# A change to a kernel

A Trainium2 kernel in Tile for eight cores. Each change is traced through the code before it is run; then its result is given, and at the end why.

## The inputs

The reference program's inputs, by name, type and shape, before any split over the cores:

~~~text
x: bfloat16 [16, 256, 256]
ctx_1024: bfloat16 [16, 120, 256]
g_xattn: bfloat16 [1]
g_ffn: bfloat16 [1]
L0_xattn_pe: bfloat16 [512, 64]
L0_xattn_W_in: bfloat16 [256, 256]
L0_xattn_b_in: bfloat16 [256]
L0_xattn_g_ln: bfloat16 [256]
L0_xattn_beta_ln: bfloat16 [256]
L0_xattn_Wp1: bfloat16 [64, 320]
L0_xattn_bp1: bfloat16 [320]
L0_xattn_Wp2: bfloat16 [320, 256]
L0_xattn_bp2: bfloat16 [256]
L0_xattn_a: bfloat16 [1]
L0_xattn_g1: bfloat16 [256]
L0_xattn_be1: bfloat16 [256]
L0_xattn_W1a: bfloat16 [256, 512]
L0_xattn_b1a: bfloat16 [512]
L0_xattn_W1b: bfloat16 [512, 256]
L0_xattn_b1b: bfloat16 [256]
L0_xattn_g2: bfloat16 [256]
L0_xattn_be2: bfloat16 [256]
L0_xattn_W2a: bfloat16 [256, 512]
L0_xattn_b2a: bfloat16 [512]
L0_xattn_W2b: bfloat16 [512, 256]
L0_xattn_b2b: bfloat16 [256]
L0_ffn_Wm: bfloat16 [256, 256]
L0_ffn_bm: bfloat16 [256]
L0_ffn_expert_emb: bfloat16 [32, 16]
L0_ffn_W1: bfloat16 [16, 32, 128]
L0_ffn_b1: bfloat16 [16, 128]
L0_ffn_W2: bfloat16 [16, 128, 32]
L0_ffn_b2: bfloat16 [16, 32]
L0_ffn_Wo: bfloat16 [256, 256]
L0_ffn_bo: bfloat16 [256]
~~~

## The kernel

This version passes the check below.

~~~python
import ml_dtypes
import numpy as np
import concourse.bass as bass
import concourse.tile as tile
from concourse import mybir
FP = mybir.dt.float32
BF = mybir.dt.bfloat16
ALU = mybir.AluOpType
ACT = mybir.ActivationFunctionType
AX = mybir.AxisListType
EPS = 1e-5
S = 120
U = 182
UH = 91
def input_shard_spec():
    return {
        "x": (None, ("core_a", "core_b", "hbm"), None),
        "ctx_1024": (("core_a", "core_b", "hbm"), None, None),
    }
def _tables():
    i128 = np.eye(128, dtype=np.float32)
    j120 = np.zeros((128, 120), np.float32)
    for s in range(120):
        j120[s, 119 - s] = 1.0
    red = np.tile(np.eye(32, dtype=np.float32), (4, 1))
    band = np.zeros((128, 2, 32), np.float32)
    for u in range(U):
        for l in range(32):
            if 0 <= u - 2 * l < S:
                band[u % UH, u // UH, l] = 1.0
    rmask = np.zeros((128, 4), np.float32)
    for p in range(128):
        rmask[p, p // 32] = 1.0
    mask8 = np.zeros((128, 8), np.float32)
    sel_a = np.zeros((128, 128), np.float32)
    for p in range(128):
        rr, s, e, hg = p // 64, (p // 32) % 2, (p // 2) % 16, p % 2
        mask8[p, s * 4 + 2 * rr + hg] = 1.0
        sel_a[e, p] = 1.0
    sel_b = np.zeros((128, 128), np.float32)
    gmask = np.zeros((128, 2, 4), np.float32)
    for p in range(128):
        sel_b[p // 8, p] = 1.0
        gmask[p, p % 2, (p // 2) % 4] = 1.0
    redt = np.zeros((128, 128), np.float32)
    for d in range(32):
        redt[d, d::32] = 1.0
    parts = dict(I128=i128, J120=j120, RED=red, BAND=band.reshape(128, 64), RM=rmask, M8=mask8,
                 SA=sel_a, SB=sel_b, GM=gmask.reshape(128, 8), REDT=redt)
    offs, o = {}, 0
    for k, v in parts.items():
        offs[k] = (o, v.shape[1])
        o += v.shape[1]
    cst = np.concatenate(list(parts.values()), axis=1).astype(ml_dtypes.bfloat16)
    tt = np.zeros((8, UH, 4), np.float32)
    for r in range(8):
        for u in range(U):
            t = 64 * r - 119 + u
            tt[r, u % UH, u // UH] = max(t, 0)
            tt[r, u % UH, 2 + u // UH] = 0.5 if t >= 0 else 0.0
    return cst, offs, tt
def kernel(tc, ins, outs):
    nc = tc.nc
    out = outs[0]
    I = {k.replace("L0_", ""): v[tuple(slice(None) for _ in v.shape)] for k, v in ins.items()}
    cst_np, offs, tt_np = _tables()
    cst_d = nc.inline_tensor(cst_np, name="cst_tab")
    tt_d = nc.inline_tensor(tt_np, name="t_tab")
    one_d = nc.inline_tensor(np.ones((1, 4096), ml_dtypes.bfloat16), name="one_tab")
    hank_d = nc.dram_tensor("hank", [U, 256], BF)
    gate_a = [nc.dram_tensor(f"gate_a{i}", [128, 256], BF) for i in range(2)]
    gate_b = [nc.dram_tensor(f"gate_b{i}", [128, 256], BF) for i in range(2)]
    pid = nc.partition_id()
    V, A, G_, PE = nc.vector, nc.scalar, nc.gpsimd, nc.tensor
    with (
        tc.sbuf_pool(name="c", bufs=1) as cp,
        tc.sbuf_pool(name="w", bufs=2) as wp,
        tc.psum_pool(name="ps", bufs=1) as pp,
    ):
        ORDERED = {mybir.EngineType.PE, mybir.EngineType.Activation, mybir.EngineType.DVE}
        manual = tc.manual_schedule(engines=ORDERED | {mybir.EngineType.SP, mybir.EngineType.Pool})
        manual.__enter__()
        def big(name, dt=FP, cols=1024):
            return pp.tile([128, cols], dt, name=name, tag="big", bufs=2)
        def sm(name, dt=FP, cols=512, tag="sm"):
            return pp.tile([128, cols], dt, name=name, tag=tag, bufs=2 if tag == "sm" else 1)
        def T(shape, dt, name, **kw):
            return cp.tile(shape, dt, name=name, **kw)
        def W(shape, dt, name, tag=None, **kw):
            return wp.tile(shape, dt, name=name, tag=tag or name, **kw)
        ncst = cst_np.shape[1]
        cst = T([128, ncst], BF, "cst")
        nc.sync.dma_start(out=cst[:], in_=cst_d[:])
        C = {k: cst[:, o : o + n] for k, (o, n) in offs.items()}
        I128, J120, RED = C["I128"], C["J120"], C["RED"]
        BAND = C["BAND"].rearrange("p (a l) -> p a l", a=2)
        pe_sb = T([128, 4, 64], BF, "pe_sb")
        A.dma_start(out=pe_sb[:], in_=I["xattn_pe"].rearrange("(n p) d -> p n d", p=128))
        wp1 = T([65, 320], BF, "wp1")
        G_.dma_start(out=wp1[:64], in_=I["xattn_Wp1"])
        G_.dma_start(out=wp1[64:65], in_=I["xattn_bp1"].unsqueeze(0))
        ctx = T([S, 2, 256], BF, "ctx")
        nc.sync.dma_start(out=ctx[:], in_=I["ctx_1024"].rearrange("b s c -> s b c"))
        w_in = T([128, 2, 256], BF, "w_in")
        A.dma_start(out=w_in[:], in_=I["xattn_W_in"].rearrange("(k p) c -> p k c", p=128))
        rows = T([1, 1536], BF, "rows")
        pos = [0]
        def row(name, n, eng):
            r = rows[:, pos[0] : pos[0] + n]
            pos[0] += n
            eng.dma_start(out=r, in_=I[name].unsqueeze(0))
            return r
        b_in = row("xattn_b_in", 256, A)
        wp2 = T([128, 3, 256], BF, "wp2")
        G_.dma_start(out=wp2[:, 0:2, :], in_=I["xattn_Wp2"][0:256].rearrange("(n p) c -> p n c", p=128))
        a_bc = T([128, 1], BF, "a_bc")
        nc.sync.dma_start(out=a_bc[:], in_=I["xattn_a"].unsqueeze(0).to_broadcast([128, 1]))
        tt = T([UH, 4], FP, "tt")
        nc.sync.dma_start(out=tt[:], in_=tt_d[bass.ds(pid, 1)].squeeze(0))
        nc.sync.dma_start(out=wp2[:64, 2, :], in_=I["xattn_Wp2"][256:320])
        bp2 = row("xattn_bp2", 256, nc.sync)
        x_sb = T([128, 4, 256], BF, "x_sb")
        xv = I["x"].rearrange("b l c -> (b l) c").rearrange("(n p) c -> p n c", p=128)
        G_.dma_start(out=x_sb[:], in_=xv)
        g_bc = T([UH, 256], BF, "g_bc")
        A.dma_start(out=g_bc[:], in_=I["xattn_g_ln"].unsqueeze(0).to_broadcast([UH, 256]))
        def wload(name, k, n, eng):
            t = T([128, k, n], BF, name)
            eng.dma_start(out=t[:], in_=I[name].rearrange("(k p) c -> p k c", p=128))
            return t
        w1a = wload("xattn_W1a", 2, 512, G_)
        cols = T([128, 5, 2], BF, "cols")
        cn = {}
        def col(i, n, eng=nc.sync):
            eng.dma_start(
                out=cols[:, i, :], in_=I[n].rearrange("(k p) -> p k", p=128), allow_slow_non_contiguous=True
            )
            cn[n] = cols[:, i, :]
        bmT = T([32, 8], BF, "bmT")
        G_.dma_start(out=bmT[:], in_=I["ffn_bm"].rearrange("(h d) -> d h", d=32), allow_slow_non_contiguous=True)
        emb = T([32, 16], BF, "emb")
        G_.dma_start(out=emb[:], in_=I["ffn_expert_emb"])
        bn = T([16, 160], BF, "bn")
        G_.dma_start(out=bn[:, 0:128], in_=I["ffn_b1"])
        G_.dma_start(out=bn[:, 128:160], in_=I["ffn_b2"])
        col(4, "ffn_bm", G_)
        col(2, "xattn_g2", G_)
        col(3, "xattn_be2", G_)
        def bcast(name, eng, p=128, n=256):
            t = T([p, n], BF, name + "_bc")
            eng.dma_start(out=t[:], in_=I[name].unsqueeze(0).to_broadcast([p, n]))
            return t
        col(0, "xattn_g1")
        col(1, "xattn_be1")
        b1a = row("xattn_b1a", 512, nc.sync)
        bt4 = T([128, 64], BF, "bt4")
        for ci in range(4):
            nc.sync.dma_start(
                out=bt4[32 * ci : 32 * ci + 32, :],
                in_=I["xattn_beta_ln"][64 * ci : 64 * ci + 64].unsqueeze(0).to_broadcast([32, 64]),
            )
        w1b = wload("xattn_W1b", 4, 256, A)
        b1b_bc = bcast("xattn_b1b", nc.sync)
        b2b_bc = bcast("xattn_b2b", nc.sync)
        gx = bcast("g_xattn", nc.sync, n=1)
        gf = bcast("g_ffn", nc.sync, n=1)
        w2a = wload("xattn_W2a", 2, 512, nc.sync)
        b2a = row("xattn_b2a", 512, nc.sync)
        peT = T([65, 640], BF, "peT")
        V.memset(peT[0:64, 0:128], 0.0)
        V.memset(peT[64:65, :], 1.0)
        ones = T([128, 256], BF, "ones")
        V.memset(ones[:], 1.0)
        twos = T([1, 128], BF, "twos")
        V.memset(twos[:], 2.0)
        mhalf = T([128, 4], FP, "mhalf")
        V.memset(mhalf[:], -0.5)
        zmine = T([128, 512], BF, "zmine")
        V.memset(zmine[96:128, :], 0.0)
        def rstd(dst, var, n, p=128, mul=1.0, eps=EPS, tag=""):
            t = W([128, 4], FP, f"ve{tag}")
            V.tensor_scalar(out=t[:p, :n], in0=var, scalar1=mul, scalar2=eps, op0=ALU.mult, op1=ALU.add)
            G_.tensor_tensor(out=dst, in0=t[:p, :n], in1=mhalf[:p, :n], op=ALU.pow)
        def stats(src_of, n, p=128, tag=""):
            st = W([128, 4, 6], FP, f"st{tag}")
            mv = W([128, 4, 2], FP, f"mv{tag}")
            for t in range(n):
                V.bn_stats(out=st[:p, t, :], in_=src_of(t))
            for t in range(n):
                V.bn_aggr(out=mv[:p, t, :], in_=st[:p, t, :])
            return mv
        fbf = {n: T([128, 512], BF, n + "bf") for n in ("f1", "f2")}
        for t in fbf.values():
            G_.memset(t[:], 0.0)
        def fold(w, g, be, b, name, tag="sm"):
            wf = T([128, 2, 512], BF, name + "f")
            bp = sm(name + "bp", tag=tag)
            for k in range(2):
                V.tensor_scalar(out=wf[:, k, :], in0=w[:, k, :], scalar1=g[:, k : k + 1], scalar2=None, op0=ALU.mult)
                PE.matmul(bp[:1, :], lhsT=be[:, k : k + 1], rhs=w[:, k, :], start=(k == 0), stop=False)
            PE.matmul(bp[:1, :], lhsT=ones[0:1, 0:1], rhs=b, start=False, stop=True)
            bf = fbf[name]
            A.copy(out=bf[0:1, :], in_=bp[:1, :])
            return wf, bf
        pt = sm("pt", BF)
        for n in range(4):
            PE.transpose(out=pt[:64, 128 * n : 128 * n + 128], in_=pe_sb[:, n, :], identity=I128)
        V.tensor_copy(out=peT[0:64, 128:640], in_=pt[:64, 0:512])
        ctxT = T([128, 2, 2, S], BF, "ctxT")
        tp = sm("tp", BF, 480)
        tpv = tp[:].rearrange("p (b k s) -> p b k s", b=2, k=2)
        for b in range(2):
            for k in range(2):
                PE.transpose(out=tpv[:, b, k, :], in_=ctx[:, b, 128 * k : 128 * k + 128], identity=J120[:S, :])
        A.copy(out=ctxT[:], in_=tpv)
        stx = T([128, 4, 6], FP, "stx")
        mvx = T([128, 4, 2], FP, "mvx")
        hv = big("hv")
        hT = W([128, 3, U], BF, "hT", tag="h10", bufs=1)
        hth = W([128, 3, U], BF, "hth", tag="h11", bufs=1)
        hvs = [hv[:, 0:U], hv[:, 256 : 256 + U], hv[:, 512 : 512 + U]]
        for m in range(3):
            mm = 128 if m < 2 else 64
            PE.matmul(
                hvs[m][:mm], lhsT=wp1[:, 128 * m : 128 * m + mm], rhs=peT[:, bass.ds(pid * 64 + 9, U)],
                start=True, stop=True,
            )
        for m in range(3):
            mm = 128 if m < 2 else 64
            A.activation(out=hth[:mm, m, :], in_=hvs[m][:mm], func=ACT.Tanh, scale=0.5)
            V.scalar_tensor_tensor(
                out=hT[:mm, m, :], in0=hth[:mm, m, :], scalar=1.0, in1=hvs[m][:mm], op0=ALU.add, op1=ALU.mult
            )
            for t in ((0,), (1,), (2, 3))[m]:
                V.bn_stats(out=stx[:, t, :], in_=x_sb[:, t, :])
        for t in range(4):
            V.bn_aggr(out=mvx[:, t, :], in_=stx[:, t, :])
        ea = T([128, 1], FP, "ea")
        A.activation(out=ea[:], in_=a_bc[:], func=ACT.Exp)
        win = T([UH, 2], FP, "win")
        V.tensor_scalar(out=win[:], in0=tt[:, 0:2], scalar1=ea[:UH], scalar2=-1.0, op0=ALU.mult, op1=ALU.mult)
        A.activation(out=win[:], in_=win[:], func=ACT.Exp)
        V.tensor_tensor(out=win[:], in0=win[:], in1=tt[:, 2:4], op=ALU.mult)
        zp = sm("zp")
        zv = zp[:S].rearrange("p (b c) -> p b c", b=2)
        for b in range(2):
            for k in range(2):
                PE.matmul(zv[:, b, :], lhsT=ctxT[:, b, k, :], rhs=w_in[:, k, :], start=(k == 0), stop=False)
            PE.matmul(zv[:, b, :], lhsT=ones[0:1, :S], rhs=b_in, start=False, stop=True)
        x1 = T([128, 4, 256], FP, "x1")
        xr = x1
        xc = T([128, 4, 256], BF, "xc")
        rs1 = T([128, 4], FP, "rs1")
        rs2 = T([128, 4], FP, "rs2")
        rstd(rs2[:], mvx[:, :, 1], 4, mul=1.0 + EPS, eps=EPS * EPS)
        mvz = stats(lambda b: zv[:, b, :], 2, p=S)
        rsz = W([128, 4], FP, "rs")
        rstd(rsz[:S, :2], mvz[:S, :2, 1], 2, p=S)
        rstd(rs1[:], mvx[:, :, 1], 4)
        wh = W([UH, 2, 256], BF, "wh", tag="xT0", bufs=1)
        whg = W([UH, 2, 256], BF, "whg", tag="xT1", bufs=1)
        hp2 = sm("hp2")
        for a in range(2):
            o = hp2[:UH, 256 * a : 256 * a + 256]
            for m in range(3):
                mm = 128 if m < 2 else 64
                PE.matmul(o, lhsT=hT[:mm, m, UH * a : UH * a + UH], rhs=wp2[:mm, m, :], start=(m == 0), stop=False)
            PE.matmul(o, lhsT=twos[:, :UH], rhs=bp2, start=False, stop=True)
        for a in range(2):
            o = hp2[:UH, 256 * a : 256 * a + 256]
            V.scalar_tensor_tensor(
                out=whg[:, a, :], in0=o, scalar=win[:, a : a + 1], in1=g_bc[:], op0=ALU.mult, op1=ALU.mult
            )
            nc.sync.dma_start(out=hank_d[UH * a : UH * a + UH, :], in_=whg[:, a, :])
        for b in range(2):
            V.tensor_scalar(
                out=zmine[:S, 256 * b : 256 * b + 256], in0=zv[:, b, :], scalar1=mvz[:S, b, 0:1],
                scalar2=rsz[:S, b : b + 1], op0=ALU.subtract, op1=ALU.mult,
            )
        for a in range(2):
            A.activation(
                out=wh[:, a, :], in_=hp2[:UH, 256 * a : 256 * a + 256], func=ACT.Copy, scale=win[:, a : a + 1]
            )
        w1af, b1af = fold(w1a, cn["xattn_g1"], cn["xattn_be1"], b1a, "f1")
        zn = T([128, 8, 512], BF, "zn", tag="mk", bufs=5)
        with tc.collective(replica_groups=[list(range(8))], shared_outs=[zn[:]], sems=1) as cc:
            (recv,) = cc.sems
            cc.remote_dma_broadcast_einops(zn[:], zmine[:], remote_sem=recv, repeat="R p f -> S p R f")
            cc.wait_inc(recv, 16, acquire=[zn[:]])
        znv = zn[:].rearrange("p r (j c) -> p (r j) c", j=2)
        hk = T([S, 32, 256], BF, "hk", tag="A", bufs=1)
        for q in range(2):
            nc.sync.dma_start(
                out=hk[:, 16 * q : 16 * q + 16, :],
                in_=bass.AP(hank_d, 32 * q * 256, [[256, S], [512, 16], [1, 256]]),
            )
        hb = sm("hb", FP, 64)
        for ci in range(4):
            for a in range(2):
                PE.matmul(
                    hb[32 * ci : 32 * ci + 32, :], lhsT=BAND[:UH, a, :], rhs=wh[:, a, 64 * ci : 64 * ci + 64],
                    start=(a == 0), stop=(a == 1),
                )
        Hb = T([128, 64], FP, "Hb")
        w2b = wload("xattn_W2b", 4, 256, nc.sync)
        wm = wload("ffn_Wm", 2, 256, nc.sync)
        W1r = T([64, 16, 128], BF, "W1r")
        for r in range(2):
            nc.sync.dma_start(out=W1r[32 * r : 32 * r + 32], in_=I["ffn_W1"].rearrange("e d i -> d e i"))
        W2r = T([128, 4, 4, 32], BF, "W2r")
        for ej in range(4):
            nc.sync.dma_start(out=W2r[:, :, ej, :], in_=I["ffn_W2"][4 * ej : 4 * ej + 4].rearrange("e i d -> i e d"))
        W1s = T([128, 4, 128], BF, "W1s")
        for ej in range(4):
            nc.sync.dma_start(
                out=W1s[32 * ej : 32 * ej + 32], in_=I["ffn_W1"][4 * ej : 4 * ej + 4].rearrange("e d i -> d e i")
            )
        wo = wload("ffn_Wo", 2, 256, nc.sync)
        bo_bc = bcast("ffn_bo", nc.sync)
        def flip(src, dstT, n, tag="sm"):
            tp = sm("ft", BF, 256 * n, tag)
            tv = tp[:].rearrange("p (k t) -> p k t", k=2)
            for t in range(n):
                for k in range(2):
                    PE.transpose(
                        out=tv[:, k, 128 * t : 128 * t + 128], in_=src[:, t, 128 * k : 128 * k + 128], identity=I128
                    )
            A.copy(out=dstT, in_=tv)
        def hidden_bias(bf, alt=False):
            vs = []
            for p in range(2):
                v = sm("v") if alt else big("v", FP, 512)
                vv = v[:].rearrange("p (m t) -> p m t", m=2)
                for mi in range(2):
                    m = 2 * p + mi
                    PE.matmul(
                        vv[:, mi, :], lhsT=bf[:, 128 * m : 128 * m + 128], rhs=ones[:], start=(mi == 0), stop=False,
                        skip_group_check=True,
                    )
                vs.append(vv)
            return vs
        def hidden_mm(vs, p, xT, wf, tag=""):
            vv = vs[p]
            for mi in range(2):
                m = 2 * p + mi
                for k in range(2):
                    PE.matmul(
                        vv[:, mi, :], lhsT=wf[:, k, 128 * m : 128 * m + 128], rhs=xT[:, k, :], start=False,
                        stop=(k == 1), skip_group_check=True,
                    )
            th = W([128, 2, 256], BF, f"th{tag}")
            A.activation(out=th[:], in_=vv, func=ACT.Tanh, scale=0.5)
            return th
        def hidden_act(vs, p, th, hT_out):
            V.scalar_tensor_tensor(
                out=hT_out[:, 2 * p : 2 * p + 2], in0=th[:], scalar=1.0, in1=vs[p], op0=ALU.add, op1=ALU.mult
            )
        def hidden(vs, xT, wf, hT_out, tag=""):
            for p in range(2):
                hidden_act(vs, p, hidden_mm(vs, p, xT, wf, tag), hT_out)
        def ffn_out(hT_in, w, n=2, tag="sm"):
            o = sm("fo", tag=tag)
            for t in range(n):
                ov = o[:, 256 * t : 256 * t + 256]
                for m in range(4):
                    PE.matmul(
                        ov, lhsT=hT_in[:, m, 128 * t : 128 * t + 128], rhs=w[:, m, :], start=(m == 0), stop=(m == 3)
                    )
            return o[:].rearrange("p (t c) -> p t c", t=2)
        for t in range(4):
            V.tensor_scalar(
                out=xc[:, t, :], in0=x_sb[:, t, :], scalar1=mvx[:, t, 0:1], scalar2=rs2[:, t : t + 1],
                op0=ALU.subtract, op1=ALU.mult,
            )
        xT = [W([128, 2, 256], BF, "xT", tag=f"xT{i}", bufs=1) for i in range(2)]
        h1 = [W([128, 4, 256], BF, "h1", tag=f"h1{i}", bufs=1) for i in range(2)]
        for hf in range(2):
            flip(xc[:, 2 * hf : 2 * hf + 2, :], xT[hf][:], 2)
            if hf == 0:
                V.tensor_tensor(out=Hb[:], in0=hb[:], in1=bt4[:], op=ALU.mult)
                V.tensor_scalar(out=w1b[:], in0=w1b[:], scalar1=0.5, scalar2=None, op0=ALU.mult)
        for hf in range(2):
            hidden(hidden_bias(b1af), xT[hf], w1af, h1[hf], hf)
        tg = T([128, 2], FP, "tg")
        A.activation(out=tg[:, 0:1], in_=gx[:], func=ACT.Tanh)
        A.activation(out=tg[:, 1:2], in_=gf[:], func=ACT.Tanh)
        w2af, b2af = fold(w2a, cn["xattn_g2"], cn["xattn_be2"], b2a, "f2", tag="acc")
        er = sm("er", tag="sf")
        PE.matmul(er[:, 0:16], lhsT=C["REDT"][:32], rhs=emb[:], start=True, stop=True)
        PE.matmul(er[:, 32:40], lhsT=C["REDT"][:32], rhs=bmT[:], start=True, stop=True)
        PE.matmul(er[:, 48:64], lhsT=bn[:, 0:128], rhs=I128[:16, :16], start=True, stop=True)
        PE.matmul(er[:, 64:192], lhsT=C["SA"][:16], rhs=bn[:, 0:128], start=True, stop=True)
        PE.matmul(er[:, 192:224], lhsT=C["SB"][:16], rhs=bn[:, 128:160], start=True, stop=True)
        for t in range(4):
            V.tensor_scalar(
                out=x1[:, t, :], in0=x_sb[:, t, :], scalar1=mvx[:, t, 0:1], scalar2=rs1[:, t : t + 1],
                op0=ALU.subtract, op1=ALU.mult,
            )
        B4 = [128, 4, 256]
        V.tensor_tensor(out=x1[:], in0=x1[:], in1=b1b_bc[:].unsqueeze(1).to_broadcast(B4), op=ALU.add)
        for hf in range(2):
            V.tensor_tensor(
                out=xr[:, 2 * hf : 2 * hf + 2, :], in0=ffn_out(h1[hf], w1b), in1=x1[:, 2 * hf : 2 * hf + 2, :],
                op=ALU.add,
            )
        yp = big("yp")
        ypv = yp[:].rearrange("p (g b) -> p g b", b=16)
        for g in range(64):
            for ci in range(4):
                c = 64 * ci + g
                PE.matmul(
                    ypv[32 * ci : 32 * ci + 32, g, :], lhsT=hk[:, :, c], rhs=znv[:S, :, c], start=True, stop=True
                )
        V.tensor_scalar(out=w2b[:], in0=w2b[:], scalar1=tg[:, 0:1], scalar2=0.5, op0=ALU.mult, op1=ALU.mult)
        b2bf = T([128, 256], FP, "b2bf")
        V.tensor_scalar(out=b2bf[:], in0=b2b_bc[:], scalar1=tg[:, 0:1], scalar2=None, op0=ALU.mult)
        xb = T([128, 4, 256], FP, "xb")
        V.tensor_tensor(out=xb[:], in0=x_sb[:], in1=b2bf[:].unsqueeze(1).to_broadcast(B4), op=ALU.add)
        EB = T([128, 16, 4], BF, "EB")
        V.tensor_tensor(
            out=EB[:], in0=er[:, 0:16].unsqueeze(2).to_broadcast([128, 16, 4]),
            in1=C["RM"].unsqueeze(1).to_broadcast([128, 16, 4]), op=ALU.mult,
        )
        wmr = T([128, 2, 4, 128], BF, "wmr")
        bmc = T([128, 2], FP, "bmc")
        V.tensor_copy(out=bmc[:], in_=cn["ffn_bm"])
        bmr = T([128, 8], FP, "bmr")
        V.tensor_copy(out=bmr[:], in_=er[:, 32:40])
        b1c = T([128, 16], FP, "b1c")
        V.tensor_copy(out=b1c[:], in_=er[:, 48:64])
        B1m = T([128, 8, 128], BF, "B1m")
        V.tensor_tensor(
            out=B1m[:], in0=er[:, 64:192].unsqueeze(1).to_broadcast([128, 8, 128]),
            in1=C["M8"].unsqueeze(2).to_broadcast([128, 8, 128]), op=ALU.mult,
        )
        B2d = T([128, 2, 4, 32], BF, "B2d")
        V.tensor_tensor(
            out=B2d[:].rearrange("p a b d -> p (a b) d"), in0=er[:, 192:224].unsqueeze(1).to_broadcast([128, 8, 32]),
            in1=C["GM"].unsqueeze(2).to_broadcast([128, 8, 32]), op=ALU.mult,
        )
        for i in range(4):
            h = 4 * (i % 2) + 2 + i // 2
            G_.tensor_copy(
                out=wmr[:, :, i, :].rearrange("p k (a d) -> p k a d", a=4),
                in_=wm[:, :, 32 * h : 32 * h + 32].unsqueeze(2).to_broadcast([128, 2, 4, 32]),
            )
        Y = T([128, 16, 64], BF, "Y")
        ypt = yp[:].rearrange("p (g b) -> p b g", b=16)
        for q in range(2):
            V.tensor_tensor(
                out=Y[:, 8 * q : 8 * q + 8, :], in0=ypt[:, 8 * q : 8 * q + 8, :],
                in1=Hb[:].unsqueeze(1).to_broadcast([128, 8, 64]), op=ALU.add,
            )
        wof = T([128, 2, 256], BF, "wof")
        G_.tensor_scalar(out=wof[:], in0=wo[:], scalar1=tg[:, 1:2], scalar2=None, op0=ALU.mult)
        bof = T([128, 256], FP, "bof")
        G_.tensor_scalar(out=bof[:], in0=bo_bc[:], scalar1=tg[:, 1:2], scalar2=None, op0=ALU.mult)
        manual.__exit__(None, None, None)
        manual = tc.manual_schedule(engines=ORDERED | {mybir.EngineType.SP, mybir.EngineType.Pool})
        manual.__enter__()
        Gall = T([128, 2, 4, 2, 512], BF, "Gall", tag="A", bufs=1)
        def front(hf, F):
            tag = ("acc", "sf")[hf]
            dz = sm("dz", tag=tag)
            dzv = dz[:].rearrange("p (t c) -> p t c", t=2)
            for j in range(4):
                for ci in range(4):
                    PE.matmul(
                        dzv[32 * j : 32 * j + 32, :, 64 * ci : 64 * ci + 64],
                        lhsT=I128[:, 32 * ci : 32 * ci + 32],
                        rhs=Y[:].rearrange("p (t j) g -> p t j g", j=4)[:, 2 * hf : 2 * hf + 2, j, :],
                        start=True, stop=True,
                    )
            y = W([128, 2, 256], FP, "y")
            V.tensor_tensor(out=y[:], in0=dzv, in1=xr[:, 2 * hf : 2 * hf + 2, :], op=ALU.mult)
            yield
            mv = stats(lambda t: y[:, t, :], 2, tag=hf)
            rs = W([128, 4], FP, f"rs{hf}")
            rstd(rs[:, :2], mv[:, :2, 1], 2, tag=hf)
            x2 = W([128, 2, 256], FP, "x2")
            vv = hidden_bias(b2af, alt=hf == 1)
            yield
            yn = W([128, 2, 256], BF, "yn", tag=f"yn{hf}", bufs=1)
            for t in range(2):
                V.tensor_scalar(
                    out=yn[:, t, :], in0=y[:, t, :], scalar1=mv[:, t, 0:1], scalar2=rs[:, t : t + 1],
                    op0=ALU.subtract, op1=ALU.mult,
                )
            yT = W([128, 2, 256], BF, "yT", tag=f"xT{hf}", bufs=1)
            flip(yn, yT[:], 2, tag)
            yield
            V.scalar_tensor_tensor(
                out=x2[:], in0=y[:], scalar=tg[:, 0:1], in1=xb[:, 2 * hf : 2 * hf + 2, :], op0=ALU.mult, op1=ALU.add
            )
            h2 = W([128, 4, 256], BF, "h2", tag=f"h1{hf}", bufs=1)
            ths = [hidden_mm(vv, p, yT, w2af, hf) for p in range(2)]
            yield
            for p in range(2):
                hidden_act(vv, p, ths[p], h2)
            yield
            V.tensor_tensor(out=x2[:], in0=ffn_out(h2, w2b, tag=tag), in1=x2[:], op=ALU.add)
            yield
            mv = stats(lambda t: x2[:, t, :], 2, tag=hf)
            rs = W([128, 4], FP, f"rs{hf}")
            rstd(rs[:, :2], mv[:, :2, 1], 2, tag=hf)
            yield
            x3 = W([128, 2, 256], BF, "x3", tag=f"yn{hf}", bufs=1)
            for t in range(2):
                V.tensor_scalar(
                    out=x3[:, t, :], in0=x2[:, t, :], scalar1=mv[:, t, 0:1], scalar2=rs[:, t : t + 1],
                    op0=ALU.subtract, op1=ALU.mult,
                )
            x3T = W([128, 2, 256], BF, "x3T", tag=f"xT{hf}", bufs=1)
            flip(x3, x3T[:], 2, tag)
            yield
            tp = sm("tps", tag=tag)
            tpv = tp[:].rearrange("p (m t) -> p m t", m=2)
            for m in range(2):
                for k in range(2):
                    PE.matmul(
                        tpv[:, m, :], lhsT=wm[:, k, 128 * m : 128 * m + 128], rhs=x3T[:, k, :], start=(k == 0), stop=(k == 1)
                    )
            tT = W([128, 2, 256], BF, "tT")
            for m in range(2):
                A.activation(out=tT[:, m, :], in_=tpv[:, m, :], func=ACT.Identity, bias=bmc[:, m : m + 1])
            F.update(x2=x2, tT=tT)
            lg = sm("lg", FP, 256, tag)
            lgv = lg[:].rearrange("p (t e r m) -> p t e r m", t=2, e=16, r=4)
            for t in range(2):
                for m in range(2):
                    PE.matmul(lgv[:, t, :, :, m], lhsT=tT[:, m, 128 * t : 128 * t + 128], rhs=EB[:], start=True, stop=True)
            yield
            SH = [128, 2, 16, 8]
            def R_(shape, dt, name):
                return W(shape, dt, name, bufs=1)
            def red(dst, src, op):
                V.tensor_reduce(out=dst, in_=src.rearrange("p t e h -> p t h e"), axis=AX.X, op=op)
            def bc(s):
                return s[:].unsqueeze(2).to_broadcast(SH)
            trep = W([128, 2, 512], BF, "trep")
            def repeat(rr):
                tr = sm("tr")
                for hg in range(2):
                    o = tr[:, 256 * hg : 256 * hg + 256]
                    for k in range(2):
                        PE.matmul(o, lhsT=wmr[:, k, 2 * rr + hg, :], rhs=x3T[:, k, :], start=(k == 0), stop=(k == 1))
                return tr
            def repeat_out(rr, tr):
                for hg in range(2):
                    h = 4 * hg + 2 + rr
                    A.activation(
                        out=trep[:, rr, 256 * hg : 256 * hg + 256], in_=tr[:, 256 * hg : 256 * hg + 256],
                        func=ACT.Identity, bias=bmr[:, h : h + 1],
                    )
            F.update(trep=trep)
            lgn = lg[:].rearrange("p (t e h) -> p t e h", t=2, e=16)
            m1 = R_([128, 2, 8], FP, "m1")
            red(m1[:], lgn, ALU.max)
            d = R_(SH, FP, "d")
            V.tensor_tensor(out=d[:], in0=lgn, in1=bc(m1), op=ALU.subtract)
            tr = repeat(0)
            th = R_(SH, FP, "eth")
            A.activation(out=th[:], in_=d[:], func=ACT.Exp)
            o1 = R_(SH, BF, "o1")
            V.tensor_scalar(out=o1[:], in0=d[:], scalar1=0.0, scalar2=None, op0=ALU.is_ge)
            d2 = R_(SH, FP, "d2")
            V.scalar_tensor_tensor(out=d2[:], in0=o1[:], scalar=-1e30, in1=d[:], op0=ALU.mult, op1=ALU.add)
            GA = R_([128, 2, 128], BF, "GA")
            def onehot(s, oh):
                for t in range(2):
                    A.copy(
                        out=GA[:, t].rearrange("p (r s e g) -> p r s e g", r=2, s=2, e=16)[:, :, s],
                        in_=oh[:, t, :, 4:8].rearrange("p e (r g) -> p r e g", r=2),
                    )
            onehot(0, o1)
            yield
            m2 = R_([128, 2, 8], FP, "m2")
            red(m2[:], d2[:], ALU.max)
            o2 = R_(SH, BF, "o2")
            V.tensor_tensor(out=o2[:], in0=d2[:], in1=bc(m2), op=ALU.is_ge)
            e2 = R_([128, 2, 8], FP, "e2")
            F["exp"] = A.activation(out=e2[:], in_=m2[:], func=ACT.Exp)
            yield
            onehot(1, o2)
            z = R_([128, 2, 8], FP, "z")
            red(z[:], th[:], ALU.add)
            wt = R_([128, 2, 2, 2, 4], FP, "wt")
            zv = z[:].rearrange("p t (k r) -> p t k r", k=2)
            V.reciprocal(out=wt[:, :, :, 0].rearrange("p k t r -> p t k r"), in_=zv)
            V.tensor_tensor(
                out=wt[:, :, :, 1].rearrange("p k t r -> p t k r"), in0=e2[:].rearrange("p t (k r) -> p t k r", k=2),
                in1=wt[:, :, :, 0].rearrange("p k t r -> p t k r"), op=ALU.mult,
            )
            ga = sm("ga", BF, 256)
            for t in range(2):
                PE.transpose(out=ga[:, 128 * t : 128 * t + 128], in_=GA[:, t], identity=I128)
            yield
            repeat_out(0, tr)
            GTa = W([128, 256], BF, "GTa")
            A.copy(out=GTa[:], in_=ga[:])
            gda, gdb = gate_a[hf], gate_b[hf]
            nc.sync.dma_start(out=gda[:], in_=GTa[:])
            Gb = Gall[:, hf]
            GJb = W([128, 2, 2, 512], BF, "GJb")
            mk = []
            def onehots(j):
                mk.append(T([128, 2, 4, 512], BF, "mk", tag="mk", bufs=5))
                nc.sync.dma_start(
                    out=mk[j][:, 0].rearrange("p e t -> p (e t)"),
                    in_=bass.AP(gda, j * 8192, [[2048, 4], [0, 32], [1, 2048]]),
                )
            def rows_of(j):
                nc.sync.dma_start(
                    out=mk[j][:, 1].rearrange("p e t -> p (e t)"),
                    in_=bass.AP(gdb, 64 * 256 + j * 2048, [[0, 128], [1, 2048]]),
                )
            def gates(g):
                nc.sync.dma_start(
                    out=Gb[:, g].rearrange("p r t -> p (r t)"),
                    in_=bass.AP(gdb, g * 1024, [[4096, 4], [0, 32], [1, 1024]]),
                )
            onehots(0)
            F.update(GTa=GTa, mk=mk)
            yield
            GB = R_([128, 2, 128], BF, "GB")
            GC = R_([128, 2, 128], BF, "GC")
            gd1 = d
            gd2 = d2
            for oh, gdx, s in ((o1, gd1, 0), (o2, gd2, 1)):
                for k in range(2):
                    V.tensor_tensor(
                        out=gdx[:, :, :, 4 * k : 4 * k + 4], in0=oh[:, :, :, 4 * k : 4 * k + 4],
                        in1=wt[:, k, :, s].unsqueeze(2).to_broadcast([128, 2, 16, 4]), op=ALU.mult,
                    )
            V.tensor_tensor(
                out=GC[:].rearrange("p t (e h) -> p t e h", e=16), in0=gd1[:], in1=gd2[:], op=ALU.add
            )
            A.copy(
                out=GB[:, :, 0:64].rearrange("p t (e r) -> p t e r", e=16),
                in_=GC[:].rearrange("p t (e h) -> p t e h", e=16)[:, :, :, 0:4],
            )
            gj = R_([128, 2, 4, 2, 4], FP, "gj")
            for s, oh in enumerate((o1, o2)):
                V.tensor_reduce(
                    out=gj[:].rearrange("p t ej s r -> p (t ej) s r")[:, :, s],
                    in_=oh[:].rearrange("p t (ej eg) h -> p (t ej) h eg", ej=4)[:, :, 4:8],
                    axis=AX.X, op=ALU.add,
                )
            with nc.allow_low_precision(reason="sums of zeros and at most one 1"):
                for t in range(2):
                    V.tensor_reduce(
                        out=GB[:, t, 64:96].rearrange("p (a c) -> p a c", a=4),
                        in_=GA[:, t].rearrange("p (a ej c) -> p a c ej", a=4, ej=4), axis=AX.X, op=ALU.add,
                    )
            V.tensor_tensor(
                out=GB[:, :, 96:128].rearrange("p t (ej c) -> p t ej c", ej=4),
                in0=gj[:].rearrange("p t ej s r -> p t ej (s r)"),
                in1=wt[:, 1].rearrange("p t s r -> p t (s r)").unsqueeze(2).to_broadcast([128, 2, 4, 8]), op=ALU.mult,
            )
            yield
            gp = sm("gp", BF, 512, ("acc", "sm")[hf])
            gpv = gp[:].rearrange("p (a t) -> p a t", a=2)
            for t in range(2):
                PE.transpose(out=gpv[:, 0, 128 * t : 128 * t + 128], in_=GB[:, t], identity=I128)
                PE.transpose(out=gpv[:, 1, 128 * t : 128 * t + 128], in_=GC[:, t], identity=I128)
            GTb = W([128, 2, 256], BF, "GTb")
            A.copy(out=GTb[:], in_=gpv)
            G_.dma_start(out=gdb[:], in_=GTb[:, 0, :])
            rows_of(0)
            if hf == 0:
                onehots(1)
            gates(0)
            nc.sync.dma_start(
                out=GJb[:].rearrange("p s r t -> p (s r t)"),
                in_=bass.AP(gdb, 96 * 256, [[2048, 4], [0, 32], [1, 2048]]),
            )
            if hf == 0:
                rows_of(1)
            for g in range(1, 4):
                gates(g)
            for j in range(2 - hf, 4):
                onehots(j)
                rows_of(j)
            G_.tensor_tensor(
                out=x2[:], in0=x2[:], in1=bof[:].unsqueeze(1).to_broadcast([128, 2, 256]), op=ALU.add
            )
            F.update(GTb=GTb, Gb=Gb, GJb=GJb)
            yield
            repeat_out(1, repeat(1))
            yield
        def d1(F, k, first):
            e = 4 * (k % 4) + k // 4
            pre = big("pre")
            for r in range(2):
                PE.matmul(
                    pre[:, 512 * r : 512 * r + 512], lhsT=W1r[32 * r : 32 * r + 32, e, :],
                    rhs=F["tT"][32 * r : 32 * r + 32], start=True, stop=True,
                )
            hm = W([128, 1024], BF, "hm", bufs=HM)
            gelu = A.activation(out=hm[:], in_=pre[:], func=ACT.Gelu, bias=b1c[:, e : e + 1])
            if first:
                tc.add_manual_dep(
                    gelu.ins, first.ins.name,
                    mybir.DependencyInfo(mybir.DependencyClass.NoSync, mybir.DependencyReason.DATA),
                    reason="one activation table load",
                )
            F.setdefault("hm", []).append(hm)
        def d2_eo(F, g, between=None):
            F["M"] = []
            for r in range(2):
                eo = sm("eo")
                for ej in range(4):
                    PE.matmul(
                        eo[32 * ej : 32 * ej + 32, :], lhsT=W2r[:, g, ej, :],
                        rhs=F["hm"][4 * g + ej][:, 512 * r : 512 * r + 512], start=True, stop=True,
                    )
                M = W([128, 512], BF, "M", bufs=3)
                V.tensor_tensor(out=M[:], in0=eo[:], in1=F["Gb"][:, g, r, :], op=ALU.mult)
                F["M"].append(M)
                if between and r == 0:
                    between()
        def d2_red(F, g):
            for r in range(2):
                PE.matmul(
                    F["comb"][32 * r : 32 * r + 32, :], lhsT=RED, rhs=F["M"][r][:], start=False, stop=(g == 3),
                    skip_group_check=True,
                )
        def m1_mask(F, j):
            rr, s = j // 2, j % 2
            F["xm"] = []
            for eg in range(4):
                xm = W([128, 512], BF, "xm", bufs=6)
                eng = G_ if eg == 0 else V
                eng.tensor_tensor(out=xm[:], in0=F["trep"][:, rr, :], in1=F["mk"][j][:, 0, eg, :], op=ALU.mult)
                F["xm"].append(xm)
        def warm(ps, n):
            for _ in range(n):
                PE.matmul(ps[:], lhsT=I128, rhs=cst[:, 0:512], start=True, stop=True, skip_group_check=True)
        def m1_mm(F, j, between=None, idle=0):
            rr, s = j // 2, j % 2
            pre = sm("mpre", tag="sf")
            warm(pre, idle)
            for hg in range(2):
                PE.matmul(
                    pre[:, 256 * hg : 256 * hg + 256], lhsT=B1m[:, 4 * s + 2 * rr + hg, :], rhs=F["GTa"][:],
                    start=(hg == 0), stop=False, skip_group_check=True,
                )
            for i, eg in enumerate((1, 2, 3, 0)):
                PE.matmul(
                    pre[:], lhsT=W1s[:, eg, :], rhs=F["xm"][eg][:], start=False, stop=(i == 3), skip_group_check=True
                )
                if between and i == 1:
                    between()
            hs = W([128, 512], BF, "hs")
            A.activation(out=hs[:], in_=pre[:], func=ACT.Gelu)
            F["hs"] = hs
        def m2_mask(F, j):
            rr, s = j // 2, j % 2
            F["he"] = []
            for eg in range(4):
                he = W([128, 512], BF, "he", bufs=4)
                eng = G_ if eg == 0 else V
                eng.tensor_tensor(out=he[:], in0=F["hs"][:], in1=F["mk"][j][:, 1, eg, :], op=ALU.mult)
                F["he"].append(he)
        def m2_mm(F, j, between=None):
            rr, s = j // 2, j % 2
            eo = sm("meo")
            for i, eg in enumerate((1, 2, 3, 0)):
                PE.matmul(
                    eo[:], lhsT=W2r[:, eg].rearrange("p a d -> p (a d)"), rhs=F["he"][eg][:],
                    start=(i == 0), stop=(i == 3),
                )
                if between and i == 1:
                    between()
            M = W([128, 512], BF, "M", bufs=3)
            V.tensor_tensor(out=M[:], in0=eo[:], in1=F["GJb"][:, s, rr, :], op=ALU.mult)
            F.setdefault("MM", {})[j] = M
        def m2_red(F, j):
            rr, s = j // 2, j % 2
            PE.matmul(
                F["comb"][64 + 32 * rr : 96 + 32 * rr, :], lhsT=RED, rhs=F["MM"][j][:], start=False, stop=(s == 1),
                skip_group_check=True,
            )
        def finish_cb(F):
            cb = W([128, 2, 256], BF, "cb", bufs=1)
            A.copy(out=cb[:], in_=F["comb"][:].rearrange("p (m t) -> p m t", m=2))
            F["cb"] = cb
        def finish_mm(F):
            cb = F["cb"]
            fo = sm("fin")
            for t in range(2):
                ov = fo[:, 256 * t : 256 * t + 256]
                for m in range(2):
                    PE.matmul(ov, lhsT=cb[:, m, 128 * t : 128 * t + 128], rhs=wof[:, m, :], start=(m == 0), stop=(m == 1))
            F["fin"] = fo
        def finish(hf, F):
            fo = F["fin"]
            mine = W([128, 512], BF, "mine", bufs=1)
            V.tensor_tensor(out=mine[:], in0=fo[:], in1=F["x2"][:].rearrange("p t c -> p (t c)"), op=ALU.add)
            ev = [W([128, 8, 256], BF, "ev") for _ in range(2)]
            with tc.collective(replica_groups=[list(range(8))], shared_outs=[e[:] for e in ev], sems=2) as cc:
                for t in range(2):
                    cc.remote_dma_broadcast_einops(
                        ev[t][:], mine[:, 256 * t : 256 * t + 256], remote_sem=cc.sems[t], repeat="R p f -> S p R f"
                    )
                for t in range(2):
                    cc.wait_inc(cc.sems[t], 16, acquire=[ev[t][:]])
            for t in range(2):
                for j in range(4):
                    b = 4 * (2 * hf + t) + j
                    eng = (nc.sync, A)[j % 2] if hf else nc.sync
                    eng.dma_start(out=out[b].rearrange("(r l) c -> l r c", r=8), in_=ev[t][32 * j : 32 * j + 32])
        HM = 11
        F = [{}, {}]
        todo = [(n, k) for n in range(2) for k in range(16)]
        used = [0]
        def next_d1(cnt=1, first=None):
            for _ in range(cnt):
                if todo and "tT" in F[todo[0][0]] and 32 - len(todo) - used[0] < HM:
                    hf, k = todo.pop(0)
                    d1(F[hf], k, first)
        fr = [front(hf, F[hf]) for hf in range(2)]
        order = [0]
        for _ in range(8):
            order += [0, 1]
        order += [0, 1, 0, 0, 0, 0, 0, 1, 1, 1]
        for hf in order:
            next(fr[hf])
        manual.__exit__(None, None, None)
        manual = tc.manual_schedule(engines=ORDERED | {mybir.EngineType.SP})
        manual.__enter__()
        def unit(n):
            return F[n // 4], n % 4
        def start_comb(hf):
            f = F[hf]
            comb = pp.tile([128, 512], FP, name="comb", tag="acc", bufs=1)
            f["comb"] = comb
            for hg in range(2):
                PE.matmul(
                    comb[:, 256 * hg : 256 * hg + 256], lhsT=B2d[:, hg].rearrange("p r d -> p (r d)"),
                    rhs=f["GTb"][:, 1, :], start=(hg == 0), stop=False, skip_group_check=True,
                )
        next_d1(2, F[1]["exp"])
        m1_mask(*unit(0))
        m1_mm(*unit(0), idle=8)
        next(fr[1])
        next_d1(2)
        start_comb(0)
        m2_mask(*unit(0))
        next(fr[1])
        m1_mask(*unit(1))
        next_d1(1)
        d2_eo(*unit(0))
        used[0] += 4
        next(fr[1])
        next_d1(2)
        next(fr[0])
        for n in range(8):
            if n < 7:
                m1_mm(*unit(n + 1), between=next_d1)
            if n < 6:
                m1_mask(*unit(n + 2))
            if n == 4:
                finish_cb(F[0])
            else:
                if n > 0:
                    m2_red(*unit(n - 1))
                d2_red(*unit(n))
            m2_mm(*unit(n), between=next_d1)
            if n < 7:
                m2_mask(*unit(n + 1))
            if n == 4:
                finish_mm(F[0])
                finish(0, F[0])
                start_comb(1)
                d2_red(*unit(n))
            if n == 2:
                next(fr[1])
            if n < 7:
                d2_eo(*unit(n + 1), between=next_d1)
                used[0] += 4
                next_d1(1)
            if n % 4 == 3:
                m2_red(*unit(n))
        finish_cb(F[1])
        finish_mm(F[1])
        finish(1, F[1])
        manual.__exit__(None, None, None)
~~~

## The check

Each version is built for the chip and then run in the instruction-level simulator with its race detector on. The run must end, and the outputs must be finite and agree with the reference within bounds. A version can fail by a data race, a semaphore race, a deadlock, NaN or inf, wrong values, a read of memory that it has not written, or a refusal by the build. The simulator fills memory that was never written with NaN and refuses most reads of bytes that still belong to an earlier tile. Tile gives a tile its slot at its first write; tiles of one tag take their slots in the order in which the code first writes them, while other ready work may be reordered; a deadlock over slots is found when the kernel is built. The race detector takes semaphore waits and drains, with what follows from them, as order. Queue order serves between TensorE's matmuls and transposes, except in the row-tile case below; on another engine it does not order a compute instruction's write after an earlier compute instruction's read, whatever the distance. It also counts as data races, when nothing orders them, two engines on one PSUM bank and 32-partition quadrant, reads included; two matmuls from different row tiles of one tiling mode into one bank and quadrant; and two Pool instructions in which different Q7 cores both read or both write the same 16 partitions, the cores being counted from each operand's start partition. A wait on an engine's compute instruction covers its earlier compute instructions. Most reads of SBUF or PSUM bytes last written under another tensor's name are refused, padding included.

## Change 1, to the kernel above

~~~diff
--- before.py
+++ after.py
@@ -41,7 +41,7 @@
     gmask = np.zeros((128, 2, 4), np.float32)
     for p in range(128):
         sel_b[p // 8, p] = 1.0
-        gmask[p, p % 2, (p // 2) % 4] = 1.0
+        gmask[p, (p // 4) % 2, p % 4] = 1.0
     redt = np.zeros((128, 128), np.float32)
     for d in range(32):
         redt[d, d::32] = 1.0
@@ -304,8 +304,8 @@
         Hb = T([128, 64], FP, "Hb")
         w2b = wload("xattn_W2b", 4, 256, nc.sync)
         wm = wload("ffn_Wm", 2, 256, nc.sync)
-        W1r = T([64, 16, 128], BF, "W1r")
-        for r in range(2):
+        W1r = T([128, 16, 128], BF, "W1r")
+        for r in range(4):
             nc.sync.dma_start(out=W1r[32 * r : 32 * r + 32], in_=I["ffn_W1"].rearrange("e d i -> d e i"))
         W2r = T([128, 4, 4, 32], BF, "W2r")
         for ej in range(4):
@@ -439,7 +439,7 @@
             in1=C["GM"].unsqueeze(2).to_broadcast([128, 8, 32]), op=ALU.mult,
         )
         for i in range(4):
-            h = 4 * (i % 2) + 2 + i // 2
+            h = 4 + i
             G_.tensor_copy(
                 out=wmr[:, :, i, :].rearrange("p k (a d) -> p k a d", a=4),
                 in_=wm[:, :, 32 * h : 32 * h + 32].unsqueeze(2).to_broadcast([128, 2, 4, 32]),
@@ -525,10 +525,10 @@
                 A.activation(out=tT[:, m, :], in_=tpv[:, m, :], func=ACT.Identity, bias=bmc[:, m : m + 1])
             F.update(x2=x2, tT=tT)
             lg = sm("lg", FP, 256, tag)
-            lgv = lg[:].rearrange("p (t e r m) -> p t e r m", t=2, e=16, r=4)
+            lgv = lg[:].rearrange("p (t e m r) -> p t e m r", t=2, e=16, r=4)
             for t in range(2):
                 for m in range(2):
-                    PE.matmul(lgv[:, t, :, :, m], lhsT=tT[:, m, 128 * t : 128 * t + 128], rhs=EB[:], start=True, stop=True)
+                    PE.matmul(lgv[:, t, :, m, :], lhsT=tT[:, m, 128 * t : 128 * t + 128], rhs=EB[:], start=True, stop=True)
             yield
             SH = [128, 2, 16, 8]
             def R_(shape, dt, name):
@@ -547,7 +547,7 @@
                 return tr
             def repeat_out(rr, tr):
                 for hg in range(2):
-                    h = 4 * hg + 2 + rr
+                    h = 4 + 2 * rr + hg
                     A.activation(
                         out=trep[:, rr, 256 * hg : 256 * hg + 256], in_=tr[:, 256 * hg : 256 * hg + 256],
                         func=ACT.Identity, bias=bmr[:, h : h + 1],
@@ -691,10 +691,10 @@
         def d1(F, k, first):
             e = 4 * (k % 4) + k // 4
             pre = big("pre")
-            for r in range(2):
+            for r in (0, 2, 1, 3):
                 PE.matmul(
-                    pre[:, 512 * r : 512 * r + 512], lhsT=W1r[32 * r : 32 * r + 32, e, :],
-                    rhs=F["tT"][32 * r : 32 * r + 32], start=True, stop=True,
+                    pre[:, 256 * r : 256 * r + 256], lhsT=W1r[32 * r : 32 * r + 32, e, :],
+                    rhs=F["tT"][32 * r : 32 * r + 32, 0, :], start=r % 2 == 0, stop=True, skip_group_check=True,
                 )
             hm = W([128, 1024], BF, "hm", bufs=HM)
             gelu = A.activation(out=hm[:], in_=pre[:], func=ACT.Gelu, bias=b1c[:, e : e + 1])
@@ -720,10 +720,10 @@
                 if between and r == 0:
                     between()
         def d2_red(F, g):
-            for r in range(2):
+            for r in range(4):
                 PE.matmul(
-                    F["comb"][32 * r : 32 * r + 32, :], lhsT=RED, rhs=F["M"][r][:], start=False, stop=(g == 3),
-                    skip_group_check=True,
+                    F["comb"][32 * r : 32 * r + 32, 0:256], lhsT=RED, rhs=F["M"][r // 2][:, 256 * (r % 2) : 256 * (r % 2) + 256],
+                    start=False, stop=(g == 3), skip_group_check=True,
                 )
         def m1_mask(F, j):
             rr, s = j // 2, j % 2
@@ -777,10 +777,12 @@
             F.setdefault("MM", {})[j] = M
         def m2_red(F, j):
             rr, s = j // 2, j % 2
-            PE.matmul(
-                F["comb"][64 + 32 * rr : 96 + 32 * rr, :], lhsT=RED, rhs=F["MM"][j][:], start=False, stop=(s == 1),
-                skip_group_check=True,
-            )
+            for hg in range(2):
+                r = 2 * rr + hg
+                PE.matmul(
+                    F["comb"][32 * r : 32 * r + 32, 256:512], lhsT=RED, rhs=F["MM"][j][:, 256 * hg : 256 * hg + 256],
+                    start=False, stop=(s == 1), skip_group_check=True,
+                )
         def finish_cb(F):
             cb = W([128, 2, 256], BF, "cb", bufs=1)
             A.copy(out=cb[:], in_=F["comb"][:].rearrange("p (m t) -> p m t", m=2))
@@ -847,7 +849,6 @@
         next_d1(2)
         start_comb(0)
         m2_mask(*unit(0))
-        next(fr[1])
         m1_mask(*unit(1))
         next_d1(1)
         d2_eo(*unit(0))
@@ -857,16 +858,18 @@
         next(fr[0])
         for n in range(8):
             if n < 7:
-                m1_mm(*unit(n + 1), between=next_d1)
+                m1_mm(*unit(n + 1))
             if n < 6:
                 m1_mask(*unit(n + 2))
+            next_d1(1)
             if n == 4:
                 finish_cb(F[0])
             else:
                 if n > 0:
                     m2_red(*unit(n - 1))
                 d2_red(*unit(n))
-            m2_mm(*unit(n), between=next_d1)
+            next_d1(1)
+            m2_mm(*unit(n))
             if n < 7:
                 m2_mask(*unit(n + 1))
             if n == 4:
@@ -874,10 +877,11 @@
                 finish(0, F[0])
                 start_comb(1)
                 d2_red(*unit(n))
-            if n == 2:
+            if n in (0, 2):
                 next(fr[1])
+            next_d1(1)
             if n < 7:
-                d2_eo(*unit(n + 1), between=next_d1)
+                d2_eo(*unit(n + 1))
                 used[0] += 4
                 next_d1(1)
             if n % 4 == 3:
~~~

### Trace

1. The hunks, in diff order.
- `_tables`: `gmask` indexes `[p, (p // 4) % 2, p % 4]`, which feeds GM and then B2d.
- `W1r`: 128 partitions instead of 64, filled by four SP DMAs instead of two.
- `wmr`: its head is `h = 4 + i`.
- `lgv`: viewed `p t e m r`, so the matmul output is `lgv[:, t, :, m, :]`.
- `repeat_out`: bias head `4 + 2 * rr + hg`.
- `d1`: four K=32 matmuls in order 0, 2, 1, 3 into `pre` (tag big, 1024 fp32, two banks), 256 columns each, with `start=r % 2 == 0`.
- `d2_red`: four matmuls into comb, columns 0:256.
- `m2_red`: two matmuls into comb, columns 256:512.
- Prologue and loop: one `next(fr[1])` moves from before the loop to n=0, and the `between=next_d1` callbacks become plain `next_d1(1)` calls.

2. Head numbering. tT partition 32r+d, index m, holds head 4m+r. The old lg position was 2r+m; the new one is 4m+r, the true head. GC is laid out (e h), so row p=8e+h. The new gmask gives m=(p//4)%2 and r=p%4. For p=13, h=5, m=1 and r=1, which agrees. B2d[:, hg] goes to comb columns 256*hg, so hg plays m. This hunk closes.

3. The masked heads. GA takes `oh[:, t, :, 4:8]` split as (r g), so position 4+2rr+g. `wmr` slot i=2*rr+hg has head 4+i, and `repeat_out` uses bias column 4+2rr+hg of `bmr`, which `bmT` orders by true head. At rr=1, hg=0 all three give 6. Values agree.

4. The dense heads are positions 0..3, which are m=0, r=0..3. `d1` reads `F["tT"][32 * r : 32 * r + 32, 0, :]` and writes columns 256r. The gates come from GB columns (e r), four r of 256 tokens per e, read as `Gb[:, g, r, :]` with 512 columns per half. Half 0 is r=0,1, matching pre columns 0:512. `d2_red` takes `M[r // 2]`, columns 256*(r%2), into comb rows 32r, columns 0:256. `m2_red` sends r=2rr+hg to columns 256:512. `cb` then reads (m t). Values agree.

5. W1r writers: r=0..3 fill partitions 0..127 before any `d1`, and each matmul's lhsT and rhs start at the same partition 32r, a legal row tile. The allocator reserves bytes on all partitions, so space does not grow.

6. Accumulation bits in `d1`. r=0 (start) clears bank 0 of pre and writes columns 0:256; r=1 without start finds columns 256:512 clear and overwrites. r=2 and r=3 do the same in bank 1. As arithmetic in queue order this gives the right values.

7. Is queue order enough for r=0 and r=1? Banks by hand: pre is 4096 bytes per partition, 2 KiB per bank.
- r=0 writes bytes 0:1024, bank 0, from row tile 0.
- r=2 writes bytes 2048:3072, bank 1, from row tile 64.
- r=1 writes bytes 1024:2048, bank 0, from row tile 32.
- r=3 writes bytes 3072:4096, bank 1, from row tile 96.

All outputs cover 128 partitions, so all four quadrants are shared. Thus r=0 and r=1 are two matmuls of the same mode (K=32, M=128), from different row tiles, in one bank and quadrant; likewise r=2 and r=3. The Trainium skill's PSUM page says that different row tiles may not access one bank at the same time and that software must synchronise them; at four or more columns it reports the collision error. Here each matmul has 256 columns.

8. Does anything put a wait between r=0 and r=1? The inputs of r=1 are W1r[32:64], from an SP DMA issued long before, and tT[:, 0, :], written by the same ACT instruction that r=0 needs. Neither is a wait on r=0's completion. The only matmul between them is r=2, on the same engine, in the other bank. No reader of pre sits between; the Gelu follows all four. Tile gives two TensorE instructions only queue order. Disjoint columns do not help, because the rule goes by bank and quadrant. The order 0, 2, 1, 3 spaces the pair by one matmul, but a K=32 tile runs concurrently with tiles in other row groups: the TensorE page puts their starts about 4 ns apart while each streams 256 columns. So the pair overlaps and nothing orders it.

9. Contrast with the old lines: `pre[:, 512 * r : 512 * r + 512]` put r=0 in bank 0 and r=1 in bank 1, so row tiles never shared a bank inside one pre. Reuse of a big slot waits for the Gelu, which waits for the matmuls. The new column split is what introduces the fault, and it occurs in the first `next_d1(2, ...)`.

10. The comb matmuls: RED spans 128 rows, so no row tiles arise. Outputs at 0, 32, 64 and 96 are separate quadrants; `start_comb` sets start only once, at hg=0, and both later reductions use start=False on columns already written. Closed.

11. `lgv[:, t, :, m, :]` has shape (16, 4), steps 8 and 1, against EB (16, 4). Each start clears bits only and nothing accumulates. Closed.

12. Generator counts, for a deadlock at build. `order` advances fr[0] 15 times and fr[1] 12 times. fr[1] then gets 13 and 14 before the loop, 15 at n=0 and 16 at n=2, within its 16 yields. Stage 15 issues mk tiles for j=1..3 of half 1. With five slots and zn first, these take the slots of half 0's j=0,1,2. The last readers of j=0 and j=1 are `m2_mask(*unit(0))` and `m2_mask(*unit(1))`, both earlier in the code. j=2 is freed by `m2_mask(*unit(2))` at n=1, which needs no later SP DMA. No cycle. Unit 4 first uses half 1's data at n=2's `m1_mask`, whose trep rr=0 and mk[0] come from stage 13; `mk[0][:, 1]`, Gb and GJb come from stage 15.

13. The hm ring: 5 d1 before `d2_eo(*unit(0))`, 7 entering the loop, then up to four per trip. n=0 has 10 before `d2_eo(*unit(1))`, which needs 8. In-flight count is gated by `< HM`. Closed.

14. Weighing. Head order, gates, slots and counts agree, and no build refusal appears. The fault met is in `d1`: r=0 with r=1 in bank 0, and r=2 with r=3 in bank 1, from different row tiles with no wait. It is in every d1 on every schedule, and the check lists it as a data race. The forecast is a failure by PSUM bank conflict.

Verdict before the run: it fails with a data race (chance of passing: 4 in 100).

### Result

The version failed with a data race.

~~~text
concourse.bass_interp.WorkerRaceCondition: Worker process crashed during simulation: 1 (exit code 1), 2 (exit code 1), 3 (exit code 1), 4 (exit code 1), 5 (exit code 1), 6 (exit code 1), 7 (exit code 1), 8 (exit code 1)
Worker 1 raised bass_rust.PsumBankConflict: PSUM bank conflict (core 0): PE WRITE(pre_1046) and the earlier PE WRITE(pre_1046) both use PSUM bank 2, partitions 0-31, and nothing orders them: the earlier instruction is PE instruction #874 and engine PE is only synchronized with PE instructions through #872. PSUM collision: two Tensor Engine matmuls from different row tiles (stationary operands at SBUF partitions 0 and 32, tiling mode 32x128) write the same PSUM bank quadrant (partitions 0-127 and 0-127) without ordering. The PE array runs different row tiles of one tiling mode concurrently; on  [cut]
Prior Instruction I-1047 :  PE Matmult wait:S[Activation_88]>=26 out=[dt.float32@pre_1046_set:[[1024, 128], [1, 256]]] in=[dt.bfloat16@tT_896_set:[[512, 32], [1, 256]], dt.bfloat16@W1r_304_set:[[2048, 32], [1, 128]]] start_tensor_calc=True stop_tensor_calc=True tile_size=(32, 128) tile_position=(0, 0) ldweights=False  layer=timed_kernel
Current Instruction I-1049 :  PE Matmult out=[dt.float32@pre_1046_set+256:[[1024, 128], [1, 256]]] in=[dt.bfloat16@tT_896_set+16384:[[512, 32], [1, 256]], dt.bfloat16@W1r_304_set+65536:[[2048, 32], [1, 128]]] start_tensor_calc=False stop_tensor_calc=True tile_size=(32, 128) tile_position=(32, 0) ldweights=False  layer=timed_kernel
Prior Instruction Traceback:
File "kernel.py", line 845, in kernel
next_d1(2, F[1]["exp"])
File "kernel.py", line 823, in next_d1
d1(F[hf], k, first)
File "kernel.py", line 695, in d1
PE.matmul(
~~~

## Trying a fix

Step 7 found this fault and step 8 the missing wait. In the message, #874 (I-1047) is the r=0 matmul at tile position (0, 0), I-1049 is r=1 at (32, 0); both write pre_1046 in bank 2, and synchronization reaches only #872. The message is cut after "concurrently; on".

~~~diff
--- before.py
+++ after.py
@@ -524,5 +524,10 @@
             for m in range(2):
                 A.activation(out=tT[:, m, :], in_=tpv[:, m, :], func=ACT.Identity, bias=bmc[:, m : m + 1])
-            F.update(x2=x2, tT=tT)
+            tm = W([128, 4, 256], BF, "tm", tag="y")
+            V.tensor_tensor(
+                out=tm[:], in0=tT[:, 0, :].unsqueeze(1).to_broadcast([128, 4, 256]),
+                in1=C["RM"].unsqueeze(2).to_broadcast([128, 4, 256]), op=ALU.mult,
+            )
+            F.update(x2=x2, tT=tT, tm=tm)
             lg = sm("lg", FP, 256, tag)
             lgv = lg[:].rearrange("p (t e m r) -> p t e m r", t=2, e=16, r=4)
@@ -692,8 +697,8 @@
             e = 4 * (k % 4) + k // 4
             pre = big("pre")
-            for r in (0, 2, 1, 3):
+            for r in range(2):
                 PE.matmul(
-                    pre[:, 256 * r : 256 * r + 256], lhsT=W1r[32 * r : 32 * r + 32, e, :],
-                    rhs=F["tT"][32 * r : 32 * r + 32, 0, :], start=r % 2 == 0, stop=True, skip_group_check=True,
+                    pre[:, 512 * r : 512 * r + 512], lhsT=W1r[:, e, :],
+                    rhs=F["tm"][:, 2 * r : 2 * r + 2, :], start=True, stop=True,
                 )
             hm = W([128, 1024], BF, "hm", bufs=HM)
~~~

The masked copy keeps head r only in column block r, so a K=128 matmul over the four W1 copies gives the same sums without row tiles, one bank each. tm is 2048 bytes, exactly a y slot; both y tiles are written before either tm, and their last reader, the x2 update, comes earlier on VectorE. No space is added. The remaining risk is a fault behind the first in the moved stage 15 or d1 calls; recounting slots and hm shows none. Chance of passing: 88 in 100.

The patched version passed the check.

The run confirms that without row tiles in `d1` the program passes, and that no second fault follows; it was not run on a chip. The patch cures the fault: each K=128 matmul writes its own bank, and true heads 0 to 3 stay dense. It gives up the change's four row tiles and any overlap among them, and adds one VectorE multiply per half.

## Why change 1 failed

The rule that decides is in the check and on the Trainium skill's PSUM page: queue order does not serve between two matmuls from different row tiles of one tiling mode in one bank and quadrant. Before the change, 512 columns per row tile filled a whole bank, which kept the two tiles of a `pre` apart. The fault is real on a chip too: the page reports error 1004 for such pairs at four or more fp32 columns, and these have 256.

The trace in hindsight. The forecast was right. Steps 7 and 8 decided it. The message's bank 2 is the first bank of `pre`, which step 7 counted as bank 0 relative to the tile. The first run stopped in the first `next_d1(2, F[1]["exp"])`, after a build that bears out step 12's finding of no slot deadlock. The patched version keeps the new head numbering, gates, comb columns and moved calls and ran to outputs within bounds, which agrees with steps 2 to 4 and 10 to 13. No run tested those hunks alone.

To carry over. When matmuls run in different row tiles of one tiling mode, work out the bytes and partitions of each output: two whose outputs share a quadrant need separate PSUM banks, or a real wait or an explicit drain between them, and neither disjoint columns nor an unrelated matmul between them suffices. Where neither is at hand, masking the moving operand and using all 128 rows removes the row tiles.
